# A change to a kernel

A Trainium2 kernel in raw Bass. Each change is traced through the code before it is run; then its result is given, and at the end why.

## The inputs

From the reference program:

~~~python
kernel_name = 'mk_xattn_ffn_d4_seqx_r8_65de11'
~~~

The reference program's inputs, by name, type and shape:

~~~text
x: float32 [2, 256, 512]
ctx_4096: float32 [2, 512, 512]
mask_1x1xSxS2_ff0: float32 [1, 1, 256, 512]
L0_xattn_x1_scale: float32 [1]
L0_xattn_x1_zp: float32 [1]
L0_xattn_x2_scale: float32 [1]
L0_xattn_x2_zp: float32 [1]
L0_ffn_qweight: int32 [8, 512, 16]
L0_ffn_lut4: float32 [512, 16]
L0_ffn_lut8: float32 [512, 256]
L0_ffn_bias: float32 [512]
L1_xattn_Wq_d: float32 [512, 64]
L1_xattn_W_qk: float32 [64, 512]
L1_xattn_Wkv_d: float32 [512, 32]
L1_xattn_Wv_u: float32 [32, 512]
L1_ffn_w_gate: float32 [1376, 512]
L1_ffn_w_up: float32 [1376, 512]
L1_ffn_w_down: float32 [512, 1376]
L1_ffn_s_gate: float32 [1]
L1_ffn_s_up: float32 [1]
L1_ffn_s_down: float32 [1]
L2_xattn_q_proj_w: float32 [4096, 512]
L2_xattn_k_proj_w: float32 [1024, 512]
L2_xattn_v_proj_w: float32 [1024, 512]
L2_xattn_o_proj_w: float32 [512, 4096]
L2_xattn_q_norm_w: float32 [128]
L2_xattn_k_norm_w: float32 [128]
L2_ffn_router_weight: float32 [64, 512]
L2_ffn_router_bias: float32 [64]
L2_ffn_expert_bias: float32 [64, 512]
L3_xattn_conv_w: float32 [1, 2, 7]
L3_xattn_bn_gamma: float32 [1]
L3_xattn_bn_beta: float32 [1]
L3_ffn_Wb: float32 [512, 512]
L3_ffn_bias: float32 [512]
L3_ffn_Wr: float32 [8, 512]
L3_ffn_A: float32 [8, 16, 512]
L3_ffn_Bm: float32 [8, 512, 16]
~~~

## The kernel

This version passes the check below. Parts that the changes do not touch are left out, as marked.

~~~python
from contextlib import ExitStack
import numpy as np
import concourse.bass as bass
from concourse import mybir
F32, BF16, I32, F32R = mybir.dt.float32, mybir.dt.bfloat16, mybir.dt.int32, mybir.dt.float32r
ALU = mybir.AluOpType
ACT = mybir.ActivationFunctionType
AX = mybir.AxisListType
P = 128
B, SEQ, D = 2, 256, 512
CTX = 512
TILES = B * SEQ // P
TPB = SEQ // P
KT = D // P
CTILES = B * CTX // P
CPB = CTX // P
EPS = 1e-5
ROUND = 1.5 * 2.0 ** 23
BANKS = 8
class Own:
    def __init__(self, engine, semaphore):
        self.engine, self.semaphore, self.count = engine, semaphore, 0
# ... lines 23 to 25 left out
    def wait(self):
        self.engine.wait_ge(self.semaphore, self.count)
class Core:
    def __init__(self, nc, stack):
        self.nc, self.stack, self.norms, self.turned, self.label = nc, stack, 0, 0, ""
        self.used, self.stale = [], []
        sb = self.sbuf
        self.x = sb("x", [P, TILES, D], F32)
        self.xn = sb("xn", [P, TILES, D], F32)
        self.xnT = sb("xnT", [P, KT, TILES * P], F32)
        self.ctxT = sb("ctxT", [P, KT, B * CTX], F32)
        self.ident = sb("ident", [P, P], F32)
        self.ident16 = sb("ident16", [P, P], BF16)
        self.ones = sb("ones", [P, P], F32)
# ... lines 40 to 45 left out
        self.bank = [stack.enter_context(nc.psum_tensor(f"bank{i}", [P, 512], F32)) for i in range(BANKS)]
# ... lines 47 to 52 left out
        self.xnT_in_psum = self.keep("xnT_in_psum")
        self.xnT_ready = self.keep("xnT_ready")
# ... lines 55 to 57 left out
        self.tile_xn = self.keep("tile_xn")
        self.tile_norms = 0
        self.ctxT_loaded = self.keep("ctxT_loaded")
    def sbuf(self, name, shape, dtype, stack=None):
        return (stack or self.stack).enter_context(self.nc.sbuf_tensor(self.label + name, shape, dtype))
# ... lines 63 to 71 left out
    def keep(self, name):
        return self.stack.enter_context(self.nc.semaphore(name))
# ... lines 74 to 76 left out
def after(step, steps=1):
# ... lines 78 to 82 left out
        self.engine, self.semaphore, self.i, self.per, self.base, self.count = engine, semaphore, i, per, base, 0
# ... lines 84 to 86 left out
    def wait(self):
        value = self.base + self.count
        self.engine.wait_ge(self.semaphore, value if self.i is None else self.i * self.per + value)
class StepOwn:
    def __init__(self, engine, semaphore, step, per):
        self.engine, self.semaphore, self.step, self.per, self.count = engine, semaphore, step, per, 0
# ... lines 93 to 95 left out
    def wait(self):
        self.engine.wait_ge(self.semaphore, at(self.step, self.per, self.count))
def norm_vector(k, n):
    norm_statistics(k)
    norm_rows(k, n)
# ... lines 101 to 115 left out
def norm_gpsimd(k, n):
    g = k.nc.gpsimd
    g.wait_ge(k.variance_ready, n + 1)
    g.tensor_tensor(k.rstd[:, :], k.varep[:, :], k.minus_half[:, 0:TILES], ALU.pow).then_inc(k.rstd_ready, 1)
def norm_tensor(k, n, m, banks):
    pe = k.nc.tensor
    for t in range(TILES):
        pe.wait_ge(k.xn_ready, TILES * n + t + 1)
        if t >= 2:
            pe.wait_ge(k.xnT_ready, TILES * m + t - 1)
        for f in range(KT):
            last = pe.transpose(banks[t % 2][:, f * P:(f + 1) * P], k.xn[:, t, f * P:(f + 1) * P], k.ident[:, :])
        last.then_inc(k.xnT_in_psum, 1)
def norm_scalar(k, m, banks):
    a = k.nc.scalar
    for t in range(TILES):
        a.wait_ge(k.xnT_in_psum, TILES * m + t + 1)
        a.copy(k.xnT[:, :, t * P:(t + 1) * P],
               banks[t % 2][:, :].rearrange("p (f c) -> p f c", f=KT)).then_inc(k.xnT_ready, 1)
def tile_norms_vector(k, n, ready=None):
    v, own = k.nc.vector, k.vown
    done = {}
    def stats(t):
        if ready is not None:
            ready(t)
        own(v.bn_stats(k.stats[:, t, :], k.x[:, t, :]))
        done["s", t] = own.count
    def aggregate(t):
        v.wait_ge(own.semaphore, done["s", t])
        own(v.bn_aggr(k.meanvar[:, t, :], k.stats[:, t, :]))
        done["a", t] = own.count
    def variance(t):
        v.wait_ge(own.semaphore, done["a", t])
        v.tensor_scalar(k.varep[:, t:t + 1], k.meanvar[:, t, 1:2], EPS, None, ALU.add).then_inc(k.tile_variance, 1)
    def rows(t):
        v.wait_ge(k.tile_rstd, TILES * n + t + 1)
        v.tensor_scalar(k.xn[:, t, :], k.x[:, t, :], k.meanvar[:, t, 0:1], k.rstd[:, t:t + 1],
                        ALU.subtract, ALU.mult).then_inc(k.tile_xn, 1)
    stats(0)
    stats(1)
    aggregate(0)
    stats(2)
    variance(0)
    aggregate(1)
    stats(3)
    variance(1)
    aggregate(2)
    rows(0)
    variance(2)
    aggregate(3)
    rows(1)
    variance(3)
    rows(2)
    rows(3)
def tile_norms_gpsimd(k, n):
    g = k.nc.gpsimd
    for t in range(TILES):
        g.wait_ge(k.tile_variance, TILES * n + t + 1)
        g.tensor_tensor(k.rstd[:, t:t + 1], k.varep[:, t:t + 1], k.minus_half[:, 0:1], ALU.pow).then_inc(k.tile_rstd, 1)
INNER = 1376
# ... lines 176 to 178 left out
GATE, UP, DOWN = range(3)
class TernaryWeights:
    PIECES = [(GATE, f, P, INNER) for f in range(KT)] + [(UP, f, P, INNER) for f in range(KT)] + \
             [(DOWN, f, P, 3 * D) for f in (0, 3, 6)] + [(DOWN, 9, P, D), (DOWN, 10, TAIL1, D)]
    FIRST_OF = (0, 4, 8, 13)
    SUMMED_EARLY = 8
    def __init__(self, k, stack, dram, scratch):
        sb = lambda name, shape, dtype: k.sbuf("tw_" + name, shape, dtype, stack)
        small = lambda name, shape, dtype: k.sbuf("tw_" + name, shape, dtype)
        self.dram, self.scratch = dram, scratch
        self.total = small("total", [P, len(self.PIECES)], F32)
# ... lines 190 to 194 left out
        self.raw = sb("raw", [P, 2, PIECE], F32)
# ... lines 196 to 199 left out
        self.loaded = [k.keep(f"tw_loaded{p}") for p in range(2)]
# ... lines 201 to 205 left out
def ternary_load(k, i, loads_before):
    tw, sp = k.ternary, k.nc.sync
    w, f, rows, width = tw.PIECES[i]
# ... lines 209 to 213 left out
    sp.dma_start(target, source).then_inc(tw.loaded[n % 2], 16)
def ternary_sums_sync(k, first, end):
    tw, sp = k.ternary, k.nc.sync
    for i in range(first, end):
        if i >= 2:
            sp.wait_ge(tw.summed, i - 1)
        ternary_load(k, i, 0)
def ternary_scales_sync(k):
    tw, sp = k.ternary, k.nc.sync
# ... lines 223 to 225 left out
def ternary_sums_scalar(k, i):
    tw, a = k.ternary, k.nc.scalar
    _, _, rows, width = tw.PIECES[i]
    if i == 0:
        a.wait_ge(tw.zeroed, 1)
# ... lines 231 to 236 stand in the diff
    pe.matmul(bank[:, 0:len(tw.PIECES)], k.ones[:, :], tw.total[:, :], start=True, stop=True).then_inc(tw.total_psum, 1)
def ternary_bounds_vector(k, bank):
    tw, v = k.ternary, k.nc.vector
    v.wait_ge(tw.total_psum, 1)
    v.wait_ge(tw.scales_loaded, 48)
    for w in range(3):
        last = k.vown(v.tensor_reduce(tw.sums[:, w:w + 1], bank[:, tw.FIRST_OF[w]:tw.FIRST_OF[w + 1]], AX.X, ALU.add))
    k.vown.wait()
    v.engine_nop().then_inc(tw.totals_taken, 1)
    k.vown(v.tensor_scalar(tw.sums[:, :], tw.sums[:, :], 1.0 / (INNER * D), None, ALU.mult))
    k.vown.wait()
    k.vown(v.tensor_scalar(tw.bound[:, 0, :], tw.sums[:, :], EPS, None, ALU.add))
    k.vown(v.tensor_tensor(tw.wscale[:, :], tw.sums[:, :], tw.scales[:, :], ALU.mult))
    k.vown.wait()
    k.vown(v.reciprocal(tw.winv[:, :], tw.bound[:, 0, :]))
    k.vown(v.tensor_scalar(tw.bound[:, 1, :], tw.bound[:, 0, :], -1.0, None, ALU.mult))
    k.vown.wait()
    v.engine_nop().then_inc(tw.bounds_ready, 1)
def ternary_round_gpsimd(k):
    tw, g = k.ternary, k.nc.gpsimd
    g.wait_ge(tw.bounds_ready, 1)
    for i, (w, f, rows, width) in enumerate(tw.PIECES):
# ... lines 259 to 262 left out
        raw = tw.raw[0:rows, n % 2, 0:width]
# ... lines 264 to 269 left out
def ternary_round_sync(k):
    tw, sp = k.ternary, k.nc.sync
    count = len(tw.PIECES)
    def store(i):
        w, f, rows, width = tw.PIECES[i]
# ... lines 275 to 279 left out
        sp.dma_start(ternary_of(tw.scratch[w], w, f, rows, width, 3 * P), source).then_inc(tw.stored[n % 2], 16)
    sp.wait_ge(tw.summed, count)
# ... lines 282 to 286 left out
    store(count - 1)
    for p in range(2):
# ... lines 289 to 296 stand in the diff
    WORDS = D // BITS
    CODES = 2 ** PLANES
    OT = D // P
    with ExitStack() as s:
        ctx = k.sbuf("ctx", [P, CTILES, D], F32, s)
        q2 = k.sbuf("q2", [P, CTILES, D], BF16, s)
        q1 = k.sbuf("q1", [P, TILES, D], BF16, s)
        q1T = k.sbuf("q1T", [P, KT, TILES * P], BF16, s)
        packed = k.sbuf("packed", [P, OT * PLANES * WORDS + OT * CODES + 4], I32, s)
        planes = packed[:, 0:OT * PLANES * WORDS].rearrange("p (t w) -> p t w", t=OT)
        lut = packed[:, OT * PLANES * WORDS:OT * (PLANES * WORDS + CODES)].bitcast(F32).rearrange("p (t c) -> p t c", t=OT)
        par = packed[:, OT * (PLANES * WORDS + CODES):].bitcast(F32)
        inv = k.sbuf("inv", [P, 2], F32, s)
        off = k.sbuf("off", [P, 2], F32, s)
# ... lines 311 to 321 stand in the diff
        bits = k.sbuf("bits", [P, 2, PLANES, D], I32, s)
        diff = k.sbuf("diff", [P, OT, CODES // 2], F32, s)
        tree = k.sbuf("tree", [P, 2, CODES // 2, D], F32, s)
        weightT = k.sbuf("weightT", [P, KT, D], F32, s)
        bias = k.sbuf("bias", [1, D], F32, s)
# ... lines 327 to 336 stand in the diff
                sp.dma_start(packed[:, :], dram["L0_packed"]).then_inc(S_["packed_loaded"], 16)
                sp.dma_start(k.x[:, :, :], dram["x"].rearrange("b (t p) d -> p (b t) d", p=P)).then_inc(k.x_loaded, 16)
                for b in range(B):
                    sp.dma_start(ctx[:, b * CPB:(b + 1) * CPB, :],
                                 dram["ctx"][b].rearrange("(t p) d -> p t d", p=P)).then_inc(S_[f"ctx{b}_loaded"], 16)
                sp.dma_start(bias[:, :], dram["L0_ffn_bias"].unsqueeze(0)).then_inc(S_["bias_loaded"], 16)
                ternary_scales_sync(k)
                ternary_sums_sync(k, 0, 2)
                sp.dma_start(k.ctxT[:, :, :], dram["ctxT"].rearrange("(f p) r -> p f r", p=P)).then_inc(k.ctxT_loaded, 16)
# ... lines 346 to 348 left out
            def _(g):
# ... lines 350 to 352 left out
                g.memset(k.ident[:, :], 0.0).then_inc(S_["identity_zeroed"], 1)
# ... lines 354 to 358 left out
                g.memset(k.ones[:, :], 1.0).then_inc(S_["constants_ready"], 1)
                g.memset(ones16[:, :], 1.0).then_inc(S_["constants_ready"], 1)
                g.memset(k.ternary.total[:, :], 0.0).then_inc(k.ternary.zeroed, 1)
                g.wait_ge(S_["constants_ready"], 1)
                def leaves(o, first, end, done):
                    g.wait_ge(S_["bits_ready"], o + 1)
                    if o >= 2:
                        g.wait_ge(S_["weightT_psum"], o - 1)
                    for j in range(first, end):
                        last = g.tensor_scalar(tree[:, o % 2, j, :], bits[:, o % 2, 0, :], diff[:, o, j:j + 1],
                                               lut[:, o, 2 * j:2 * j + 1], ALU.mult, ALU.add)
                    last.then_inc(S_[done], 1)
# ... lines 371 to 375 left out
                norm_gpsimd(k, n)
                for t in range(TILES):
                    g.wait_ge(S_["x_rounded"], t + 1)
                    g.tensor_scalar(q1[:, t, :], k.xn[:, t, :], 1.0, -(ROUND + MIDDLE), ALU.mult, ALU.add)\
                     .then_inc(S_["q1_ready"], 1)
# ... lines 381 to 394 stand in the diff
                def leaves_made(o):
                    if o == 1:
# ... lines 397 to 401 left out
                def unpack(o):
                    if o >= 1:
                        v.wait_ge(S_["bits_ready"], o)
                    if o >= 2:
                        v.wait_ge(S_["weight_ready"], o - 1)
# ... lines 407 to 413 left out
                def choose(o):
                    leaves_made(o)
                    left = tree[:, o % 2, :, :]
                    for level in range(1, PLANES):
# ... lines 418 to 421 left out
                        if level == PLANES - 1:
                            ins.then_inc(S_["weight_ready"], 1)
# ... lines 424 to 432 left out
                v.tensor_tensor(diff[:, :, :], lut[:, :, 1::2], lut[:, :, 0::2], ALU.subtract).then_inc(S_["diff_ready"], 1)
                for i in range(2):
                    own(v.reciprocal(inv[:, i:i + 1], par[:, 2 * i:2 * i + 1]))
                    own(v.tensor_scalar(off[:, i:i + 1], par[:, 2 * i + 1:2 * i + 2], -1.0, MIDDLE, ALU.mult, ALU.add))
                own(v.tensor_tensor(s12[:, :], par[:, 0:1], par[:, 2:3], ALU.mult))
                own.wait()
# ... lines 439 to 446 stand in the diff
                unpack(1)
                norm_rows(k, n)
                for t in range(TILES):
                    v.wait_ge(S_["x_rectified"], t + 1)
                    v.tensor_scalar(k.xn[:, t, :], k.xn[:, t, :], 255.0, ROUND, ALU.min, ALU.add).then_inc(S_["x_rounded"], 1)
                context_round(0)
# ... lines 453 to 459 stand in the diff
                v.wait_ge(S_["x_attended"], TILES)
                norm_statistics(k)
                unpack(2)
                norm_rows(k, n + 1)
                choose(1)
# ... lines 465 to 474 stand in the diff
                    a.wait_ge(S_["bits_ready"], o + 1)
                    if o >= 2:
                        a.wait_ge(S_["weightT_psum"], o - 1)
                    for j in range(first, CODES // 2):
                        last = a.activation(tree[:, o % 2, j, :], bits[:, o % 2, 0, :], ACT.Identity,
                                            bias=lut[:, o, 2 * j:2 * j + 1], scale=diff[:, o, j:j + 1])
                    last.then_inc(S_["leaves_ready"], 1)
                def weightT_copy(o):
                    a.wait_ge(S_["weightT_psum"], o + 1)
                    a.copy(weightT[:, :, o * P:(o + 1) * P],
# ... lines 485 to 491 stand in the diff
                        a.activation(ctx[:, t, :], ctx[:, t, :], ACT.Relu, bias=par[:, 3:4], scale=inv[:, 1:2])\
                         .then_inc(S_["ctx_rectified"], 1)
                a.wait_ge(S_["diff_ready"], 1)
                leaves(0)
                a.wait_ge(S_["par_ready"], 1)
# ... lines 497 to 502 left out
                for t in range(TILES):
                    a.wait_ge(S_["q1_ready"], t + 1)
                    if t >= 2:
                        a.wait_ge(S_["rows_ready"], t - 1)
                    a.activation(junk[:, t % 2, :], q1[:, t, :], ACT.Copy, accum_out=rows[:, t:t + 1]).then_inc(S_["rows_ready"], 1)
# ... lines 508 to 539 stand in the diff
                    pe.wait_ge(S_["weight_ready"], o + 1)
                    if o >= 2:
                        pe.wait_ge(S_["weightT_ready"], o - 1)
                    for f in range(KT):
                        last = pe.transpose(WT[o % 2][:, f * P:(f + 1) * P],
                                            tree[:, o % 2, 0, f * P:(f + 1) * P], k.ident[:, :])
                    last.then_inc(S_["weightT_psum"], 1)
                def columns(b):
                    pe.wait_ge(S_["q2_ready"], CPB // 2 * (b + 1))
                    for f in range(CPB):
# ... lines 550 to 562 stand in the diff
                            last = pe.matmul(Y[t][:, o * P:(o + 1) * P], k.xnT[:, f, t * P:(t + 1) * P],
                                             weightT[:, f, o * P:(o + 1) * P], start=False, stop=f == KT - 1,
                                             skip_group_check=True)
                        if o == OT - 1:
                            last.then_inc(S_["ffn_psum"], 1)
                def add_bias():
                    pe.wait_ge(S_["bias_loaded"], 16)
                    for t in range(TILES):
                        pe.wait_ge(S_["x_attended"], t + 1)
                        pe.matmul(Y[t][:, :], k.ones[0:1, 0:P], bias[0:1, :], start=True, stop=False, skip_group_check=True)
                pe.wait_ge(S_["constants_ready"], 5)
                for t in range(TILES):
                    pe.wait_ge(S_["q1_ready"], t + 1)
                    if t >= 2:
                        pe.wait_ge(S_["q1T_ready"], t - 1)
                    for f in range(KT):
                        last = pe.transpose(WT[t % 2][:, 0:256].bitcast(BF16)[:, f * P:(f + 1) * P],
# ... lines 580 to 592 stand in the diff
                        pe.wait_ge(k.xnT_ready, TILES * m + t - 1)
# ... lines 594 to 602 stand in the diff
                feed_forward(3)
HEADS1, LQ, LKV = 16, D // 8, D // 16
class LatentWeights:
    def __init__(self, k, stack):
        sb = lambda name, shape, dtype: k.sbuf("l1_" + name, shape, dtype, stack)
        self.wq = sb("wq", [P, KT, 2 * LQ], F32)
        self.wkv = sb("wkv", [P, KT, P], F32)
# ... lines 610 to 617 stand in the diff
    sp.dma_start(lw.wkv[:, :, :], dram["wkv4"].rearrange("(f p) c -> p f c", p=P)).then_inc(lw.ctx_loaded, 16)
    sp.dma_start(lw.raw_v[:, :], dram["wv4"]).then_inc(lw.ctx_loaded, 16)
    sp.dma_start(lw.wq[:, :, :], dram["wq2"].rearrange("(f p) c -> p f c", p=P)).then_inc(lw.wq_loaded, 16)
def latent_weights_split(k):
    lw, g = k.latent, k.nc.gpsimd
    g.wait_ge(lw.qk_loaded, 16)
    g.tensor_copy(lw.wqk[:, 0, :], lw.raw_qk[:, :]).then_inc(lw.wqk_high, 1)
# ... lines 625 to 632 stand in the diff
    QUADS = HEADS // 4
    UNITS = TILES * HEADS
    PAIRS = B * HEADS // 2
    FIRST_PAIRS = 4
# ... lines 637 to 644 stand in the diff
        probs = k.sbuf("probs", [P, 4, CTX], F32, s)
        probsT = k.sbuf("probsT", [P, 8, CPB, P], F32, s)
        negmax = k.sbuf("negmax", [P, TILES, HEADS], F32, s)
        sums = k.sbuf("sums", [P, TILES, HEADS], F32, s)
        inverse = k.sbuf("inverse", [P, HEADS], F32, s)
# ... lines 650 to 663 stand in the diff
            if u < 8:
# ... lines 665 to 667 left out
        with nc.Block(no_gpsimd_drain=True) as block:
            @block.sync
            def _(sp):
                ternary_sums_sync(k, TernaryWeights.SUMMED_EARLY + 2, len(TernaryWeights.PIECES))
                ternary_round_sync(k)
# ... lines 673 to 679 stand in the diff
                def queries(p):
                    if p >= FIRST_PAIRS:
                        pe.wait_ge(S_["queries_low"], p)
                    elif p >= 2:
                        pe.wait_ge(S_["queries_low"], p - 1)
# ... lines 685 to 689 left out
                    last.then_inc(S_["queries_psum"], 1)
                def value_rows(r):
                    if r >= CPB:
                        pe.wait_ge(S_["values_ready"], r)
                    elif r >= 2:
                        pe.wait_ge(S_["values_ready"], r - 1)
                    pe.matmul(value_bank(r)[:, :], keysT[:, r // CPB, (r % CPB) * P:(r % CPB + 1) * P], wv[:, :],
                              start=True, stop=True).then_inc(S_["values_psum"], 1)
                def scores(u):
                    if u >= 3:
                        pe.wait_ge(S_["probs_ready"], u - 2)
                    if u % 2 == 0 and tile(u) % TPB == 0:
                        pe.wait_ge(S_["queries_low"], batch(u) * HEADS // 2 + head(u) // 2 + 1)
                    q = tile(u) % TPB
                    pe.matmul(S[u % 3][:, :], queriesT[:, batch(u), head(u), q * P:(q + 1) * P], keysT[:, batch(u), :],
                              start=True, stop=True).then_inc(S_["scores_psum"], 1)
# ... lines 706 to 713 left out
                def mix(quad):
                    if quad == 0:
                        pe.wait_ge(S_["queries_low"], FIRST_PAIRS - 1)
# ... lines 717 to 719 left out
                    for c in range(CPB):
                        for i in range(4):
                            u = 4 * quad + i
                            h = head(u)
                            last = pe.matmul(O[i * HD:(i + 1) * HD, quad % QUADS * P:(quad % QUADS + 1) * P],
                                             values[:, batch(u) * CPB + c, h * HD:(h + 1) * HD], probsT[:, u % 8, c, :],
                                             start=c == 0, stop=c == CPB - 1)
                    last.then_inc(S_["quads_done"], 1)
# ... lines 728 to 762 stand in the diff
                    scores(u)
                for u in range(UNITS):
# ... lines 765 to 771 left out
                    if u % HEADS == 4 and u > HEADS:
# ... lines 773 to 792 stand in the diff
                def queries_low(p):
                    v.wait_ge(S_["queries_high"], p + 1)
                    b, heads = pair_out(p)
                    now = queriesT[P // 2:P, b, heads, :]
                    v.tensor_tensor(now, pair_bank(p)[P // 2:P, :].rearrange("p (h q) -> p h q", h=2), now, ALU.subtract)\
                     .then_inc(S_["queries_low"], 1)
                def maximum(u):
                    v.wait_ge(S_["scores_psum"], u + 1)
                    v.tensor_reduce(negmax[:, tile(u), head(u):head(u) + 1], S[u % 3][:, :], AX.X, ALU.max, negate=True)\
                     .then_inc(S_["negmax_ready"], 1)
# ... lines 803 to 815 left out
                def copy_turned(u):
                    v.wait_ge(S_["probsT_psum"], u + 1)
                    v.wait_ge(S_["probsT_ready"], u)
                    if u >= 8:
# ... lines 820 to 831 stand in the diff
                        value_copy(2 + p)
# ... lines 833 to 835 left out
                for u in range(UNITS):
                    if u + 3 < UNITS:
                        maximum(u + 3)
                    for p in pairs_at(u):
                        queries_low(p)
                    if u % 4 == 3:
                        copy_turned(u)
                    if u % HEADS == 5 and u > HEADS:
# ... lines 844 to 849 stand in the diff
                        else:
# ... lines 851 to 859 left out
            def _(a):
                def queries_high(p):
                    a.wait_ge(S_["queries_psum"], p + 1)
                    b, heads = pair_out(p)
                    a.copy(queriesT[:, b, heads, :], pair_bank(p)[:, :].rearrange("p (h q) -> p h q", h=2))\
                     .then_inc(S_["queries_high"], 1)
                def exponentials(u):
                    a.wait_ge(S_["negmax_ready"], u + 1)
# ... lines 868 to 871 left out
                def copy_turned(u):
# ... lines 873 to 877 left out
                    a.copy(probsT[:, u % 8, :, :], T[u % 2][:, :].rearrange("p (c q) -> p c q", c=CPB))\
                     .then_inc(S_["probsT_ready"], 1)
                def copy_mixed(t):
                    a.wait_ge(S_["quads_done"], QUADS * (t + 1))
# ... lines 882 to 899 stand in the diff
                    exponentials(u)
# ... lines 901 to 910 left out
def layer1_ffn(k, dram):
    nc, n = k.nc, k.tile_norms
    k.tile_norms += 1
    tw = k.ternary
    I, IT, TAIL, wscale = INNER, IT1, TAIL1, tw.wscale
# ... lines 916 to 918 left out
    with ExitStack() as s:
# ... lines 920 to 939 left out
        loaded = [k.sem(f"l1f_loaded_{x}") for x in ("gate", "up", "down")]
# ... lines 941 to 946 left out
        G, U, T, O = k.bank[0:2], k.bank[2:4], k.bank[4:6], k.bank[6:8]
        with nc.Block(no_gpsimd_drain=True) as block:
            @block.sync
            def _(sp):
# ... lines 951 to 960 left out
            def _(g):
# ... lines 962 to 965 left out
            def _(a):
# ... lines 967 to 975 left out
                def x8T_copy(t):
                    for half, (first, last) in enumerate(((0, 8), (8, IT))):
                        a.wait_ge(x8T_psum, 2 * t + half + 1)
                        rows = P if half == 0 else TAIL
# ... lines 980 to 986 left out
                for t in range(TILES):
                    a.wait_ge(gate_scale_ready, t // TPB + 1)
                    for c, (c0, c1) in enumerate(CHUNKS):
                        i = NC * t + c
                        a.wait_ge(gate_psum, i + 1)
                        a.activation(relu[:, i % 2, 0:c1 - c0], G[i % 2][:, 0:c1 - c0], ACT.Relu,
                                     scale=gate_scale[:, t:t + 1]).then_inc(relu_ready, 1)
# ... lines 994 to 1005 left out
            def _(v):
                own = k.vown
                tile_norms_vector(k, n)
                def quantise4(h):
# ... lines 1010 to 1016 left out
                    tiles = range(h * TPB, (h + 1) * TPB)
# ... lines 1018 to 1051 left out
                def update(t):
                    v.wait_ge(down_psum, t + 1)
                    v.scalar_tensor_tensor(k.x[:, t, :], O[t % 2][:, :], down_scale[:, t:t + 1], k.x[:, t, :],
                                           ALU.mult, ALU.add).then_inc(x_updated, 1)
# ... lines 1056 to 1074 left out
            def _(pe):
# ... lines 1076 to 1087 left out
                def turn8(t):
                    pe.wait_ge(x8_ready, t + 1)
                    for f in range(IT):
                        rows = P if f < IT - 1 else TAIL
# ... lines 1092 to 1110 left out
                def down(t):
# ... lines 1112 to 1115 left out
                    for f in range(IT):
                        rows = P if f < IT - 1 else TAIL
# ... lines 1118 to 1141 left out
        sb = lambda name, shape, dtype: k.sbuf("l2_" + name, shape, dtype, stack)
        self.sp = k.nc.sync
        self.ctxT2 = sb("ctxT2", [P, 2, KT, B * CTX], F32R)
        self.wq = sb("wq2", [P, 2, KT, GW2], F32R)
        self.wkv = sb("wkv2", [P, 2, KT, 2 * HD2], F32R)
# ... lines 1147 to 1162 left out
def first_group_split(k, raw):
    gw, g = k.group_weights, k.nc.gpsimd
    def context(b):
        g.wait_ge(gw.ctx_loaded, 16 * (b + 1))
        rows = slice(b * CTX, (b + 1) * CTX)
# ... lines 1168 to 1183 left out
def layer2_attention(k, dram):
    nc, n, gw = k.nc, k.norms, k.group_weights
    k.norms += 1
    HEADS, GROUPS, HD, REP, GW = 32, GROUPS2, HD2, REP2, GW2
# ... lines 1188 to 1193 left out
    SCALE = HD ** -0.5
    KEYS = TPB
# ... lines 1196 to 1200 left out
    with ExitStack() as s:
        ctxT2, wq, wkv = gw.ctxT2, gw.wq, gw.wkv
# ... lines 1203 to 1205 left out
        rows = k.xn
# ... lines 1207 to 1214 left out
        keysT = k.sbuf("keysT2", [P, 2, B * CTX], F32R, s)
# ... lines 1216 to 1229 left out
        S_ = {x: k.sem(f"l2a_{x}") for x in names}
        S, T, V, R, J = k.bank[0:2], k.bank[2:4], k.bank[4], k.bank[5], k.bank[6:8]
# ... lines 1232 to 1240 left out
        def turned(step, c):
# ... lines 1242 to 1246 left out
        with nc.Block(no_gpsimd_drain=True) as block:
            @block.sync
            def _(sp):
# ... lines 1250 to 1285 left out
            def _(g):
# ... lines 1287 to 1325 left out
                def run(step, first=False, last=False):
                    following, before = after(step), after(step, -1)
# ... lines 1328 to 1359 left out
            def _(pe):
                def product(out, stationary, moving, half=None):
                    count = len(stationary)
                    tiles = range(count) if half is None else range(count)[half * count // 2:(half + 1) * count // 2]
# ... lines 1364 to 1770 left out
    for _ in range(rounds):
# ... lines 1772 to 1789 left out
    v, own, two = k.nc.vector, k.vown, (0, 1)
# ... lines 1791 to 1818 left out
        sb = lambda name, shape, dtype=F32: k.sbuf(name, shape, dtype, s)
# ... lines 1820 to 1836 left out
        total = sb("total", [P, TILES])
# ... lines 1838 to 1853 left out
        bias = sb("bias3", [P, D])
# ... lines 1855 to 1871 left out
        S_ = {x: k.sem(f"tail_{x}") for x in names}
        k.plain_ready = S_["plain_ready"]
        T = k.bank[0:2]
# ... lines 1875 to 2156 left out
                    v.tensor_tensor(k.x[:, t, :], k.bank[4 + t][:, :], k.x[:, t, :], ALU.add).then_inc(S_["x_done"], 1)
# ... lines 2158 to 2199 left out
    ternary = [nc.dram_tensor(f"ternary{w}", (INNER, D) if w == DOWN else (D, INNER), BF16, kind="Internal").ap()
               for w in range(3)]
# ... lines 2202 to 2218 left out
def layout(inputs):
# ... lines 2220 to 2237 left out
    G, H = 8, 128
    wkv = np.stack([a.pop("L2_xattn_k_proj_w").reshape(G, H, D), a.pop("L2_xattn_v_proj_w").reshape(G, H, D)], axis=1)
    wkv = wkv.reshape(G, 2 * H, D)
    a["wkvT"] = np.ascontiguousarray(np.concatenate([wkv, wkv[:1]]).reshape(-1, D).T)
    wq = a.pop("L2_xattn_q_proj_w").reshape(G, -1, D)
# ... lines 2243 to 2271 left out
~~~

## The check

Each version is built for the chip and then run in the instruction-level simulator with its race detector on. The run must end, and the outputs must be finite and agree with the reference within bounds. A version can fail by a data race, a semaphore race, a deadlock, NaN or inf, wrong values, a read of memory that it has not written, or a refusal by the build. The simulator fills memory that was never written with NaN and refuses most reads of bytes that still belong to an earlier tile.

## Change 1, to the kernel above

~~~diff
--- before.py
+++ after.py
@@ -231,6 +231,13 @@
     a.wait_ge(tw.loaded[i % 2], 16 * (i // 2 + 1))
     raw = tw.raw[0:rows, i % 2, 0:width]
     a.activation(raw, raw, ACT.Abs, accum_out=tw.total[0:rows, i:i + 1]).then_inc(tw.summed, 1)
+def ternary_sums_vector(k, i):
+    tw, v = k.ternary, k.nc.vector
+    _, _, rows, width = tw.PIECES[i]
+    v.wait_ge(tw.summed, i)
+    v.wait_ge(tw.loaded[i % 2], 16 * (i // 2 + 1))
+    v.tensor_reduce(tw.total[0:rows, i:i + 1], tw.raw[0:rows, i % 2, 0:width], AX.X, ALU.add, apply_absolute_value=True)\
+     .then_inc(tw.summed, 1)
 def ternary_totals_tensor(k, bank):
     tw, pe = k.ternary, k.nc.tensor
     pe.wait_ge(tw.summed, len(tw.PIECES))
@@ -289,8 +296,9 @@
         n = [x for x in range(count, 2 * count) if x % 2 == p]
         sp.wait_ge(tw.stored[p], 16 * len(n))
 def layer0(k, dram):
-    nc, n, m = k.nc, k.norms, k.turned
+    nc, n, m, lw, following = k.nc, k.norms, k.turned, k.latent, k.tile_norms
     k.norms += 2
+    k.tile_norms += 1
     k.turned += 1
     MIDDLE = 128.0
     PLANES, BITS = 4, 32
@@ -311,11 +319,10 @@
         s12 = k.sbuf("s12", [P, 1], F32, s)
         kd1 = k.sbuf("kd1", [P, 1], F32, s)
         d2s = k.sbuf("d2s", [P, 1], F32, s)
-        d1s = k.sbuf("d1s", [P, 1], F32, s)
         rows = k.sbuf("rows", [P, TILES], F32, s)
         corr = k.sbuf("corr", [P, TILES], F32, s)
         ones16 = k.sbuf("ones16", [P, P], BF16, s)
-        cols = k.sbuf("cols", [P, B, D], F32, s)
+        cols = k.sbuf("cols", [1, B, D], F32, s)
         junk = k.sbuf("junk", [P, 2, D], BF16, s)
         shifts = k.sbuf("shifts", [P, BITS], I32, s)
         moved = k.sbuf("moved", [P, PLANES * WORDS, BITS], I32, s)
@@ -327,10 +334,10 @@
         corr_base = k.sbuf("corr_base", [P, 1], F32, s)
         names = ("packed_loaded", "ctx_rectified", "ctx_shifted", "x_rectified", "x_rounded", "ctx0_loaded", "ctx1_loaded", "bias_loaded", "identity_zeroed", "constants_ready", "par_ready",
                  "shifts_ready", "q1_ready", "rows_ready", "q1T_psum", "q1T_ready", "q2_ready", "cols_psum", "cols_ready",
-                 "corr_ready", "x_corrected", "x_shifted", "attention_psum", "x_attended", "bias_psum",
+                 "corr_ready", "x_corrected", "attention_psum", "x_attended", "x_done",
                  "diff_ready", "bits_ready", "leaves_ready", "leaves1_pool", "leaves3_pool", "weight_ready", "weightT_psum", "weightT_ready", "ffn_psum")
         S_ = {x: k.sem(f"l0_{x}") for x in names}
-        WT, C, X, Y = k.bank[0:2], k.bank[2:4], k.bank[2:4], k.bank[4:8]
+        WT, C, X, Y, KEYS = k.bank[0:2], k.bank[2:4], k.bank[2:4], k.bank[4:8], k.bank[2:4]
         with nc.Block(no_gpsimd_drain=True) as block:
             @block.sync
             def _(sp):
@@ -381,14 +388,11 @@
                 context_codes(0)
                 context_codes(1)
                 leaves(1, 0, CODES // 2, "leaves1_pool")
-                for t in range(TILES):
-                    if t % TPB == 0:
-                        g.wait_ge(S_["cols_ready"], t // TPB + 1)
-                    g.wait_ge(S_["x_corrected"], t + 1)
-                    g.tensor_tensor(k.x[:, t, :], k.x[:, t, :], cols[:, t // TPB, :], ALU.add).then_inc(S_["x_shifted"], 1)
                 norm_gpsimd(k, n + 1)
                 leaves(3, 0, 4, "leaves3_pool")
+                g.wait_ge(S_["weight_ready"], OT)
                 latent_weights_split(k)
+                tile_norms_gpsimd(k, following)
             @block.vector
             def _(v):
                 own = k.vown
@@ -439,8 +443,7 @@
                 own(v.tensor_scalar(kd1[:, :], off[:, 0:1], float(CTX), None, ALU.mult))
                 own(v.tensor_tensor(d2s[:, :], off[:, 1:2], s12[:, :], ALU.mult))
                 own.wait()
-                own(v.tensor_tensor(corr_base[:, :], kd1[:, :], d2s[:, :], ALU.mult))
-                v.tensor_tensor(d1s[:, :], off[:, 0:1], s12[:, :], ALU.mult).then_inc(S_["par_ready"], 1)
+                v.tensor_tensor(corr_base[:, :], kd1[:, :], d2s[:, :], ALU.mult).then_inc(S_["par_ready"], 1)
                 unpack(0)
                 v.wait_ge(k.x_loaded, 16)
                 norm_statistics(k)
@@ -453,7 +456,7 @@
                 context_round(1)
                 choose(0)
                 for t in range(TILES):
-                    v.wait_ge(S_["x_shifted"], t + 1)
+                    v.wait_ge(S_["x_corrected"], t + 1)
                     v.wait_ge(S_["attention_psum"], t + 1)
                     v.scalar_tensor_tensor(k.x[:, t, :], Y[t][:, :], s12[:, 0:1], k.x[:, t, :],
                                            ALU.mult, ALU.add).then_inc(S_["x_attended"], 1)
@@ -465,10 +468,20 @@
                 unpack(3)
                 choose(2)
                 choose(3)
-                for t in range(TILES):
+                v.wait_ge(lw.wv_high, 1)
+                own(v.tensor_tensor(lw.wv[P // 2:P, :], lw.raw_v[P // 2:P, :], lw.wv[P // 2:P, :], ALU.subtract))
+                for b in range(B):
+                    v.wait_ge(lw.keys_high, b + 1)
+                    for j in (1, 3):
+                        part = slice(j * LKV, (j + 1) * LKV)
+                        own(v.tensor_tensor(lw.keysT[part, b, :], KEYS[b][part, :], lw.keysT[part, b, :], ALU.subtract))
+                def update(t):
                     v.wait_ge(S_["ffn_psum"], t + 1)
-                    own(v.tensor_tensor(k.x[:, t, :], Y[t][:, :], k.x[:, t, :], ALU.add))
-                own.wait()
+                    v.tensor_tensor(k.x[:, t, :], Y[t][:, :], k.x[:, t, :], ALU.add).then_inc(S_["x_done"], 1)
+                    v.wait_ge(S_["x_done"], t + 1)
+                tile_norms_vector(k, following, update)
+                own.wait()
+                v.wait_ge(k.tile_xn, TILES * (following + 1))
             @block.scalar
             def _(a):
                 def leaves(o, first=0):
@@ -485,7 +498,7 @@
                            WT[o % 2][:, :].rearrange("p (f c) -> p f c", f=KT)).then_inc(S_["weightT_ready"], 1)
                 def scaled_columns(b):
                     a.wait_ge(S_["cols_psum"], b + 1)
-                    a.activation(cols[:, b, :], C[b][:, :], ACT.Copy, scale=d1s[:, 0:1]).then_inc(S_["cols_ready"], 1)
+                    a.activation(cols[0:1, b, :], C[b][0:1, :], ACT.Copy, scale=off[0:1, 0:1]).then_inc(S_["cols_ready"], 1)
                 def rectified_context(b):
                     a.wait_ge(S_[f"ctx{b}_loaded"], 16)
                     for t in range(b * CPB, (b + 1) * CPB):
@@ -508,32 +521,35 @@
                     a.wait_ge(S_["q1T_psum"], t + 1)
                     a.copy(q1T[:, :, t * P:(t + 1) * P],
                            WT[t % 2][:, 0:256].bitcast(BF16).rearrange("p (f c) -> p f c", f=KT)).then_inc(S_["q1T_ready"], 1)
+                scaled_columns(0)
                 a.wait_ge(S_["rows_ready"], TILES)
                 a.activation(corr[:, :], rows[:, :], ACT.Identity, bias=corr_base[:, 0:1], scale=d2s[:, 0:1]).then_inc(S_["corr_ready"], 1)
+                scaled_columns(1)
                 a.wait_ge(S_["corr_ready"], 1)
-                for t in range(TPB):
+                for t in range(TILES):
                     a.activation(k.x[:, t, :], k.x[:, t, :], ACT.Identity, bias=corr[:, t:t + 1]).then_inc(S_["x_corrected"], 1)
-                scaled_columns(0)
-                for t in range(TPB, TILES):
-                    a.activation(k.x[:, t, :], k.x[:, t, :], ACT.Identity, bias=corr[:, t:t + 1]).then_inc(S_["x_corrected"], 1)
-                scaled_columns(1)
                 weightT_copy(0)
-                for i in range(0, 3):
+                for i in range(3):
                     ternary_sums_scalar(k, i)
-                leaves(2)
                 for t in range(TILES):
                     a.wait_ge(k.xnT_in_psum, TILES * m + t + 1)
                     a.copy(k.xnT[:, :, t * P:(t + 1) * P],
                            X[t % 2][:, :].rearrange("p (f c) -> p f c", f=KT)).then_inc(k.xnT_ready, 1)
+                leaves(2)
                 weightT_copy(1)
                 ternary_sums_scalar(k, 3)
                 leaves(3, 4)
+                ternary_sums_scalar(k, 4)
+                a.wait_ge(lw.ctx_loaded, 32)
+                a.copy(lw.wv[:, :], lw.raw_v[:, :]).then_inc(lw.wv_high, 1)
                 weightT_copy(2)
-                for i in range(4, 6):
+                for b in range(B):
+                    a.wait_ge(lw.keys_psum, b + 1)
+                    a.copy(lw.keysT[:, b, :], KEYS[b][:, :]).then_inc(lw.keys_high, 1)
+                for i in range(5, 7):
                     ternary_sums_scalar(k, i)
                 weightT_copy(3)
-                for i in range(6, TernaryWeights.SUMMED_EARLY):
-                    ternary_sums_scalar(k, i)
+                ternary_sums_scalar(k, 7)
             @block.tensor
             def _(pe):
                 def turn_weight(o):
@@ -550,13 +566,22 @@
                         last = pe.matmul(C[b][:, :], ones16[:, :], q2[:, b * CPB + f, :], start=f == 0, stop=f == CPB - 1)
                     last.then_inc(S_["cols_psum"], 1)
                 def attention(t):
+                    pe.wait_ge(S_["q1T_ready"], t + 1)
                     for f in range(CPB):
-                        last = pe.matmul(Y[t][:, :], q1T[:, f, t * P:(t + 1) * P], q2[:, t // TPB * CPB + f, :],
-                                         start=f == 0, stop=f == CPB - 1)
-                    last.then_inc(S_["attention_psum"], 1)
-                def feed_forward(o):
+                        pe.matmul(Y[t][:, :], q1T[:, f, t * P:(t + 1) * P], q2[:, t // TPB * CPB + f, :],
+                                  start=f == 0, stop=False, skip_group_check=True)
+                def attention_columns(t):
+                    pe.wait_ge(S_["cols_ready"], t // TPB + 1)
+                    pe.matmul(Y[t][:, :], k.ones[0:1, 0:P], cols[0:1, t // TPB, :], start=False, stop=True,
+                              skip_group_check=True).then_inc(S_["attention_psum"], 1)
+                def keys(b):
+                    for f in range(KT):
+                        last = pe.matmul(KEYS[b][:, :], lw.wkv[:, f, :], k.ctxT[:, f, b * CTX:(b + 1) * CTX],
+                                         start=f == 0, stop=f == KT - 1)
+                    last.then_inc(lw.keys_psum, 1)
+                def feed_forward(o, tiles=range(TILES)):
                     pe.wait_ge(S_["weightT_ready"], o + 1)
-                    for t in range(TILES):
+                    for t in tiles:
                         if o == 0:
                             pe.wait_ge(k.xnT_ready, TILES * m + t + 1)
                         for f in range(KT):
@@ -580,13 +605,17 @@
                                             q1[:, t, f * P:(f + 1) * P], k.ident16[:, :])
                     last.then_inc(S_["q1T_psum"], 1)
                 columns(0)
+                for t in range(TPB):
+                    attention(t)
                 columns(1)
-                pe.wait_ge(S_["q1T_ready"], TILES)
-                for t in range(TILES):
+                for t in range(TPB):
+                    attention_columns(t)
+                for t in range(TPB, TILES):
                     attention(t)
+                for t in range(TPB, TILES):
+                    attention_columns(t)
                 turn_weight(0)
                 add_bias()
-                pe.wait_ge(S_["cols_ready"], B)
                 for t in range(TILES):
                     pe.wait_ge(k.xn_ready, TILES * (n + 1) + t + 1)
                     if t >= 2:
@@ -594,9 +623,14 @@
                     for f in range(KT):
                         last = pe.transpose(X[t % 2][:, f * P:(f + 1) * P], k.xn[:, t, f * P:(f + 1) * P], k.ident[:, :])
                     last.then_inc(k.xnT_in_psum, 1)
-                feed_forward(0)
+                feed_forward(0, range(TPB))
                 turn_weight(1)
+                feed_forward(0, range(TPB, TILES))
                 feed_forward(1)
+                pe.wait_ge(lw.ctx_loaded, 32)
+                pe.wait_ge(k.ctxT_loaded, 16)
+                for b in range(B):
+                    keys(b)
                 turn_weight(2)
                 feed_forward(2)
                 turn_weight(3)
@@ -610,8 +644,11 @@
         self.raw_v = sb("raw_v", [P, D], F32)
         self.raw_qk = sb("raw_qk", [P, HEADS1 * P], F32)
         self.wqk = sb("wqk", [P, 2, HEADS1 * P], F32R)
-        self.qk_loaded, self.ctx_loaded, self.wq_loaded, self.wqk_high, self.wqk_low = (
-            k.keep("l1w_" + x) for x in ("qk_loaded", "ctx_loaded", "wq_loaded", "wqk_high", "wqk_low"))
+        self.wv = sb("wv", [P, D], F32R)
+        self.keysT = sb("keysT", [P, B, CTX], F32R)
+        self.qk_loaded, self.ctx_loaded, self.wq_loaded, self.wqk_high, self.wqk_low, self.wv_high, self.keys_psum, \
+            self.keys_high = (k.keep("l1w_" + x) for x in ("qk_loaded", "ctx_loaded", "wq_loaded", "wqk_high", "wqk_low",
+                                                           "wv_high", "keys_psum", "keys_high"))
 def latent_loads(k, dram):
     lw, sp = k.latent, k.nc.sync
     sp.dma_start(lw.raw_qk[:, :], dram["wqk8"]).then_inc(lw.qk_loaded, 16)
@@ -625,8 +662,7 @@
     g.wait_ge(lw.wqk_high, 1)
     g.tensor_tensor(lw.wqk[:, 1, :], lw.raw_qk[:, :], lw.wqk[:, 0, :], ALU.subtract).then_inc(lw.wqk_low, 1)
 def layer1_attention(k, dram):
-    nc, n, m, lw = k.nc, k.norms, k.turned, k.latent
-    k.norms += 1
+    nc, n, m, lw = k.nc, k.tile_norms - 1, k.turned, k.latent
     k.turned += 1
     HEADS, HD = HEADS1, D // HEADS1
     SCALE = LKV ** -0.5
@@ -637,8 +673,7 @@
     COUNT_AT = range(5, 61, 7)
     head, tile, batch = lambda u: u % HEADS, lambda u: u // HEADS, lambda u: u // (HEADS * TPB)
     with ExitStack() as s:
-        wv = k.sbuf("wv", [P, D], F32R, s)
-        keysT = k.sbuf("keysT", [P, B, CTX], F32R, s)
+        wv, keysT = lw.wv, lw.keysT
         values = k.sbuf("values", [P, CTILES, D], F32, s)
         latentT = k.sbuf("latentT", [P, TILES * P], F32R, s)
         queriesT = k.sbuf("queriesT", [P, B, HEADS, SEQ], F32R, s)
@@ -650,14 +685,15 @@
         mixedT = k.sbuf("mixedT", [P, D], F32, s)
         mixed = k.sbuf("mixed", [P, D], F32, s)
         k.flags = k.sbuf("flags", [P, 2, CTX], BF16, s)
-        names = ("keys_psum", "keys_high", "keys_low", "values_psum", "values_ready", "latent_psum", "latent_high",
-                 "latent_low", "wv_high", "wv_low", "queries_psum", "queries_high", "queries_low", "scores_psum", "negmax_ready",
+        names = ("values_psum", "values_ready", "latent_psum", "latent_high",
+                 "latent_low", "queries_psum", "queries_high", "queries_low", "scores_psum", "negmax_ready",
                  "probs_ready", "probsT_psum", "probsT_ready", "quads_done", "mixedT_ready", "mixed_psum", "inverse_ready",
                  "mixed_ready", "x_updated")
         S_ = {x: k.sem(f"l1a_{x}") for x in names}
         S, T, O, Q, X = k.bank[0:3], k.bank[3:5], k.bank[5], k.bank[6], k.bank[7]
-        KEYS = k.bank[0:2]
+        first = k.bank[0:2]
         value_bank = lambda r: k.bank[2] if r in (0, 2) else X
+        latent_bank = lambda b: (O, Q)[1 - b]
         pair_bank = lambda p: O if p < FIRST_PAIRS and p % 2 == 0 else Q
         pair_out = lambda p: (p // (HEADS // 2), slice(p % (HEADS // 2) * 2, p % (HEADS // 2) * 2 + 2))
         def pairs_at(u):
@@ -673,7 +709,6 @@
             @block.gpsimd
             def _(g):
                 k.clear_stale()
-                norm_gpsimd(k, n)
                 ternary_round_gpsimd(k)
             @block.tensor
             def _(pe):
@@ -728,35 +763,36 @@
                 def turn_mixed(t):
                     if t >= 1:
                         pe.wait_ge(S_["mixed_ready"], t)
+                    else:
+                        pe.wait_ge(k.ternary.totals_taken, 1)
                     pe.wait_ge(S_["mixedT_ready"], t + 1)
                     for g in range(QUADS):
                         last = pe.transpose(X[:, g * P:(g + 1) * P], mixedT[:, g * P:(g + 1) * P], k.ident[:, :])
                     last.then_inc(S_["mixed_psum"], 1)
-                pe.wait_ge(lw.ctx_loaded, 32)
-                pe.wait_ge(k.ctxT_loaded, 16)
-                for b in range(B):
+                for t in range(TILES):
+                    pe.wait_ge(k.tile_xn, TILES * n + t + 1)
+                    if t >= 2:
+                        pe.wait_ge(k.xnT_ready, TILES * m + t - 1)
                     for f in range(KT):
-                        last = pe.matmul(KEYS[b][:, :], lw.wkv[:, f, :], k.ctxT[:, f, b * CTX:(b + 1) * CTX],
-                                         start=f == 0, stop=f == KT - 1)
-                    last.then_inc(S_["keys_psum"], 1)
-                norm_tensor(k, n, m, T)
-                pe.wait_ge(lw.wq_loaded, 16)
-                pe.wait_ge(k.xnT_ready, TILES * (m + 1))
-                for f in range(KT):
-                    last = pe.matmul(Q[:, :], lw.wq[:, f, :], k.xnT[:, f, :], start=f == 0, stop=f == KT - 1)
-                last.then_inc(S_["latent_psum"], 1)
-                pe.wait_ge(S_["wv_low"], 1)
-                pe.wait_ge(S_["keys_low"], B)
+                        last = pe.transpose(first[t % 2][:, f * P:(f + 1) * P], k.xn[:, t, f * P:(f + 1) * P], k.ident[:, :])
+                    last.then_inc(k.xnT_in_psum, 1)
                 value_rows(0)
                 value_rows(1)
-                ternary_totals_tensor(k, KEYS[0])
+                pe.wait_ge(lw.wq_loaded, 16)
+                for b in range(B):
+                    pe.wait_ge(k.xnT_ready, TILES * m + TPB * (b + 1))
+                    rows = slice(b * SEQ, (b + 1) * SEQ)
+                    for f in range(KT):
+                        last = pe.matmul(latent_bank(b)[:, 0:SEQ], lw.wq[:, f, :], k.xnT[:, f, rows], start=f == 0, stop=f == KT - 1)
+                    last.then_inc(S_["latent_psum"], 1)
                 pe.wait_ge(lw.wqk_low, 1)
                 pe.wait_ge(S_["latent_low"], 1)
                 for p in range(FIRST_PAIRS):
+                    if p == 1:
+                        pe.wait_ge(S_["latent_low"], B)
                     queries(p)
                     if p < 2:
                         value_rows(2 + p)
-                pe.wait_ge(k.ternary.totals_taken, 1)
                 for u in range(3):
                     if u == 2:
                         pe.wait_ge(S_["values_ready"], CPB - 1)
@@ -773,20 +809,14 @@
                         turn_mixed(tile(u) - 1)
                     if u % 2 == 1 and u < 2 * CPB:
                         value_rows(CPB + u // 2)
+                    if u == 10:
+                        pe.wait_ge(S_["values_ready"], B * CPB)
+                        ternary_totals_tensor(k, X)
                 mix(UNITS // 4 - 1)
                 turn_mixed(TILES - 1)
             @block.vector
             def _(v):
                 own = k.vown
-                norm_vector(k, n)
-                v.wait_ge(S_["wv_high"], 1)
-                v.tensor_tensor(wv[P // 2:P, :], lw.raw_v[P // 2:P, :], wv[P // 2:P, :], ALU.subtract).then_inc(S_["wv_low"], 1)
-                for b in range(B):
-                    v.wait_ge(S_["keys_high"], b + 1)
-                    for j in (1, 3):
-                        rows = slice(j * LKV, (j + 1) * LKV)
-                        last = v.tensor_tensor(keysT[rows, b, :], KEYS[b][rows, :], keysT[rows, b, :], ALU.subtract)
-                    last.then_inc(S_["keys_low"], 1)
                 def value_copy(r):
                     v.wait_ge(S_["values_psum"], r + 1)
                     v.tensor_copy(values[:, r, :], value_bank(r)[:, :]).then_inc(S_["values_ready"], 1)
@@ -820,12 +850,15 @@
                         v.wait_ge(S_["quads_done"], u // 4 - 1)
                     v.tensor_copy(probsT[:, u % 8, :, :], T[u % 2][:, :].rearrange("p (c q) -> p c q", c=CPB))\
                      .then_inc(S_["probsT_ready"], 1)
-                v.wait_ge(S_["latent_high"], 1)
-                v.scalar_tensor_tensor(latentT[LQ:P, :], Q[LQ:P, :], SCALE, latentT[LQ:P, :],
-                                       ALU.mult, ALU.subtract).then_inc(S_["latent_low"], 1)
+                def latent_low(b):
+                    v.wait_ge(S_["latent_high"], b + 1)
+                    v.scalar_tensor_tensor(latentT[LQ:P, b * SEQ:(b + 1) * SEQ], latent_bank(b)[LQ:P, 0:SEQ], SCALE,
+                                           latentT[LQ:P, b * SEQ:(b + 1) * SEQ], ALU.mult, ALU.subtract)\
+                     .then_inc(S_["latent_low"], 1)
                 value_copy(0)
                 value_copy(1)
-                ternary_bounds_vector(k, KEYS[0])
+                for b in range(B):
+                    latent_low(b)
                 for p in range(FIRST_PAIRS):
                     queries_low(p)
                     if p < 2:
@@ -844,6 +877,10 @@
                         add_mixed(tile(u) - 1)
                     if u % 2 == 1 and u < 2 * CPB:
                         value_copy(CPB + u // 2)
+                    if u in (2, 4, 6):
+                        ternary_sums_vector(k, len(TernaryWeights.PIECES) - 3 + (2, 4, 6).index(u))
+                    if u == 12:
+                        ternary_bounds_vector(k, X)
                     if u in COUNT_AT:
                         if counts < 4:
                             bisection_start_count(k, own, counts)
@@ -882,18 +919,14 @@
                     if t >= 1:
                         a.wait_ge(S_["mixed_psum"], t)
                     a.copy(mixedT[:, :], O[:, :]).then_inc(S_["mixedT_ready"], 1)
-                for i in range(TernaryWeights.SUMMED_EARLY, len(TernaryWeights.PIECES) - 2):
+                norm_scalar(k, m, first)
+                ternary_sums_scalar(k, TernaryWeights.SUMMED_EARLY)
+                for b in range(B):
+                    a.wait_ge(S_["latent_psum"], b + 1)
+                    a.activation(latentT[:, b * SEQ:(b + 1) * SEQ], latent_bank(b)[:, 0:SEQ], ACT.Copy, scale=SCALE)\
+                     .then_inc(S_["latent_high"], 1)
+                for i in range(TernaryWeights.SUMMED_EARLY + 1, len(TernaryWeights.PIECES) - 3):
                     ternary_sums_scalar(k, i)
-                a.wait_ge(lw.ctx_loaded, 32)
-                a.copy(wv[:, :], lw.raw_v[:, :]).then_inc(S_["wv_high"], 1)
-                for b in range(B):
-                    a.wait_ge(S_["keys_psum"], b + 1)
-                    a.copy(keysT[:, b, :], KEYS[b][:, :]).then_inc(S_["keys_high"], 1)
-                for i in range(len(TernaryWeights.PIECES) - 2, len(TernaryWeights.PIECES)):
-                    ternary_sums_scalar(k, i)
-                norm_scalar(k, m, T)
-                a.wait_ge(S_["latent_psum"], 1)
-                a.activation(latentT[:, :], Q[:, :], ACT.Copy, scale=SCALE).then_inc(S_["latent_high"], 1)
                 for p in range(FIRST_PAIRS):
                     queries_high(p)
                 for u in range(2):
~~~

### Trace

**1. Hunks, in order.**
- New `ternary_sums_vector`: reads `tw.raw`, writes a column of `tw.total`, increments `summed`.
- `layer0` header: `following = k.tile_norms`. `d1s` goes, `cols` shrinks to one partition, `x_done` is new, and KEYS is banks 2:4.
- gpsimd: the `x_shifted` loop goes; a `weight_ready` wait and `tile_norms_gpsimd` are added.
- vector, layer 0: `corr_base` signals `par_ready`; low halves of `lw.wv` and `lw.keysT`; per-tile `update` and norms.
- scalar, layer 0: `scaled_columns` on row 0, reordered sums, `wv_high` and `keys_high` copies.
- PE, layer 0: `attention`, `attention_columns`, `keys`, split `feed_forward(0)`.
- `LatentWeights` gains `wv`, `keysT` and three kept semaphores.
- Layer 1: `n = k.tile_norms - 1`, `first` = banks 0:2, `latent_bank`, latents split by batch, totals moved to X at u == 10, vector sums at u = 2, 4, 6.

**2. Piece sums.** PIECES has 4 + 4 + 3 + 2 = 13 entries. Scalar sums 0..7 in layer 0, then 8, then `range(9, 10)`, so 9. Vector sums 10, 11, 12. Could two engines incrementing `summed` meet one wait? `v.wait_ge(tw.summed, i)` makes vector start at 10, after all scalar increments, and then wait on its own increments. Load 12 waits for `summed` 11, so slot 0 is free after piece 10. The total is 13, as PE expects.

**3. Attention columns.** `cols` row 0 holds the column sum times `off`. `start=False` adds it to Y[t], and `s12` multiplies later, which replaces `d1s`. `off` is read after scalar's `par_ready` wait. The removed `cols_ready, B` wait protected banks 2 and 3 before the X transposes. `attention_columns(2)` waits for `cols_ready` 2 earlier in PE's order, so that hazard is covered. `attention(t)` waits `q1T_ready` t+1; by t = 3 all four have been copied, before `turn_weight` reuses WT.

**4. Keys in layer 0.** KEYS shares banks 2 and 3 with X. `feed_forward(0)` over all tiles waits `k.xnT_ready` up to 4, so scalar has read X. Vector reads KEYS[b] after `keys_high` b+1. Parts 32:64 and 96:128 match across both operands, with one PSUM input. Scalar now waits `lw.ctx_loaded` before sums 5 to 7; whether sync issues the latent loads before loads that need those sums stands in left-out lines 346-348, and is not guessed at.

**5. Norm ahead of layer 1.** `update(t)` waits `ffn_psum` t+1 and then `x_done` t+1 before `bn_stats`. `xn` is overwritten only after `ffn_psum`, which PE raises after its transposes of `xn`. `following` = 0 in layer 0, layer 1 reads `n` = 0, and layer1_ffn would take 1: consistent counts. The removed `wv_low` and `keys_low` waits concern writes issued with `own` earlier on vector, and PE's `k.tile_xn` waits at the start of layer 1 cover them, since vector raises `tile_xn` on compute issued after those writes.

**6. Split latents in layer 1, banks by number.** O = bank 5, Q = bank 6.
- `latent_bank = lambda b: (O, Q)[1 - b]` gives b = 0 → Q, b = 1 → O.
- `pair_bank = lambda p: O if p < FIRST_PAIRS and p % 2 == 0 else Q` gives p = 0 → O, p = 1 → Q.

PE writes Q for latent 0, then O for latent 1, incrementing `latent_psum` to 1 and 2. Scalar reads Q, then O, raising `latent_high`; vector's `latent_low(b)` reads the same banks, raising `latent_low`.

**7. Is bank O free when pair 0 is written?** Before the pair loop PE waits `pe.wait_ge(lw.wqk_low, 1)` and `pe.wait_ge(S_["latent_low"], 1)`. The value 1 means that vector finished batch 0, in Q. It says nothing of O.

Then p = 0: `if p == 1` is false, and in `queries(0)` neither `p >= FIRST_PAIRS` nor `p >= 2` holds, so its printed waits give none. The pair's product goes to `pair_bank(0)` = O, the bank from which `queries_high(0)` and `queries_low(0)` take it. The matmul lines themselves are left out, but both printed consumers fix the bank.

Still pending at `latent_low` = 1 are vector's `latent_low(1)`, which reads `O[LQ:P, 0:SEQ]`, and possibly scalar's activation from `O[:, 0:SEQ]`. `latent_low(1)` is issued after `latent_low(0)` on vector, so the increment that releases PE precedes that read.

**8. Does some other wait close it?** `latent_low` reaches B only at p == 1, before the write of Q, the bank already drained at 1. `wqk_low` was raised by gpsimd in layer 0. `xnT_ready` concerns scalar's earlier copies. PE order does place pair 0 after latent matmul 1, but not after its readers. So a PE write to bank 5 and reads of bank 5 by vector and scalar are unordered. The Trainium skill's PSUM page says that a TensorE write and another engine's access to one bank and quadrant at once raise a collision, without arbitration. Late reads would also take query data as latent data for batch 1.

**9. Other banks in layer 1.** `scores(2)` writes bank 2 after `values_ready` 3. Totals on X at u == 10 wait for `values_ready` 8. `turn_mixed(0)` at u = 20 waits `totals_taken`, which vector raises at u = 12. Vector's sums at u = 2, 4, 6 need only loads and earlier sums, so PE's wait at u = 10 is met without a cycle.

**10. Weighing.** The sync order in step 4 is unseen and carries no verdict. The pair 0 write over latent 1 in bank O rests on printed mappings and waits, and lacks an order on every schedule. The forecast is a data race in PSUM bank 5 at the start of layer 1's query pairs.

Verdict before the run: it fails with a data race (chance of passing: 4 in 100).

### Result

The version failed with a data race.

~~~text
PsumBankConflict: PSUM bank conflict (core 0): Activation READ(bank5) and the earlier PE WRITE(bank5) both use PSUM bank 5, partitions 0-31, and nothing orders them: the earlier instruction is PE instruction #182 and engine Activation is only synchronized with PE instructions through #178.
Prior Instruction I-847 :  PE Matmult out=[dt.float32@bank5_set+256:[[512, 128], [1, 256]]] in=[dt.float32r@layer1_attention_latentT_set:[[512, 128], [1, 256]], dt.float32r@l1_wqk_set+2176:[[4096, 128], [1, 128]]] start_tensor_calc=False stop_tensor_calc=True tile_size=(128, 128) tile_position=(0, 0)  update:S[l1a_queries_psum]++1
Current Instruction I-2111 : ACT Activation wait:S[l1a_latent_psum]>=2 out=[dt.float32r@layer1_attention_latentT_set+256:[[512, 128], [1, 256]]] in=[dt.float32@bank5_set:[[512, 128], [1, 256]], 0, 0.1767766952966369, 0] func=ActivationFunctionType.Copy  update:S[l1a_latent_high]++1
~~~

## Trying a fix

Step 7 found it: PE #182, the pair 0 product updating `queries_psum`, meets the `latent_psum` >= 2 Activation read of bank5, synchronized only through #178. The slip is `[1 - b]`. Latent 0 belongs in O, so that `latent_low` 1 frees pair 0's bank and B frees Q.

~~~diff
--- before.py
+++ after.py
@@ -694,5 +694,5 @@
         first = k.bank[0:2]
         value_bank = lambda r: k.bank[2] if r in (0, 2) else X
-        latent_bank = lambda b: (O, Q)[1 - b]
+        latent_bank = lambda b: (O, Q)[b]
         pair_bank = lambda p: O if p < FIRST_PAIRS and p % 2 == 0 else Q
         pair_out = lambda p: (p // (HEADS // 2), slice(p % (HEADS // 2) * 2, p % (HEADS // 2) * 2 + 2))
~~~

With latent 0 in O, `latent_low` 1 follows both reads of O before pair 0, and `latent_low` 2 follows both reads of Q before pair 1. Pair 0 reads `latentT` columns 0 to 255, which are batch 0 and finished at 1. No count or allocation changes. The remaining risk is a later fault, such as in the piece sums or totals on X, whose printed waits appear sufficient. Chance of passing: 93 in 100.

The patched version passed the check.

The run bears out the swap: with latent 0 in O and latent 1 in Q, the patched version passed, though it was not run on a chip. The patch cures the fault and gives up neither the split by batch nor the late wait for B. Moving that wait ahead of `queries(0)` would also do, at the cost of the overlap of pair 0 with latent 1's readers.

## Why change 1 failed

The rule comes from the Trainium skill's PSUM page: a PE write and another engine's access to one bank and quadrant must be ordered. Before the change one latent result sat in Q alone, and PE waited for its `latent_low` before the first pair.

A chip is exposed too: the PSUM page says that such a collision is not arbitrated, raises an error and mostly gives the reader wrong data. Whether the accesses would meet there was not tried.

The trace in hindsight. The forecast was right. Steps 6 to 8 hold and decided it: the bank numbers, then the wait value 1 set against the bank of batch 1. Step 7 put vector's `latent_low(1)` first and scalar's activation as "possibly"; the message names the activation, and both readers lay behind the same missing wait. Step 4 left the sync order open because its lines are left out; the patched version keeps those lines and ran to the end in the simulator. Step 7 also left the pair matmul's lines unseen, and the message confirms its output in bank 5.

To carry over. When a result is split by batch over PSUM banks that later work reuses, list for each bank its last reader on each engine, and check that the next writer is ordered after each of them, directly or through another engine's wait, and not just after the readers of the first half.
